# A change to a kernel

A Trainium2 kernel in Tile. Each change is traced through the code before it is run; then its result is given, and at the end why.

## The inputs

The reference program's inputs, by name, type and shape:

~~~text
L0_attn_input_tensor: float32 [8, 512, 256]
L0_attn_ln_gamma: float32 [256]
L0_attn_ln_beta: float32 [256]
L0_attn_W_in: float32 [256, 1160]
L0_attn_b_in: float32 [1160]
L0_attn_A_log: float32 [8]
L0_attn_D_skip: float32 [8]
L0_attn_dt_bias: float32 [8]
L0_attn_W_out: float32 [512, 256]
L0_attn_b_out: float32 [256]
L0_ffn_Wq: float32 [256, 256]
L0_ffn_bq: float32 [256]
L0_ffn_Wk: float32 [256, 256]
L0_ffn_bk: float32 [256]
L0_ffn_Wv: float32 [256, 256]
L0_ffn_bv: float32 [256]
L0_ffn_Wo: float32 [256, 256]
L0_ffn_bo: float32 [256]
L0_ffn_router_w: float32 [256, 1]
L0_ffn_router_b: float32 [1]
L0_ffn_W1: float32 [4, 256, 1024]
L0_ffn_b1: float32 [4, 1024]
L0_ffn_W2: float32 [4, 1024, 256]
L0_ffn_b2: float32 [4, 256]
L0_ffn_ln1_g: float32 [256]
L0_ffn_ln1_b: float32 [256]
L0_ffn_ln2_g: float32 [256]
L0_ffn_ln2_b: float32 [256]
~~~

## The kernel

This version passes the check below. Parts that the changes do not touch are left out, as marked.

~~~python
from contextlib import ExitStack
import concourse.bass as bass
import concourse.tile as tile
from concourse import mybir
from concourse.masks import make_identity, make_upper_triangular, make_lower_triangular
from concourse._compat import with_exitstack
F32 = mybir.dt.float32
FR = mybir.dt.float32r
BF = mybir.dt.bfloat16
I32 = mybir.dt.int32
AF = mybir.ActivationFunctionType
ALU = mybir.AluOpType
AX = mybir.AxisListType
P = 128
DM = 256
KD = DM // P
BATCH = 8
SEQ = 512
NC = SEQ // P
INNER = 512
STATE = 64
MH = 8
MHD = INNER // MH
PROJ = 2 * INNER + 2 * STATE + MH
AH = 16
AD = DM // AH
SLOT = 32
NG = AH * SLOT // P
GH = P // SLOT
NE = 4
DFF = 1024
NF = DFF // P
EPS = 1e-5
R_GAM = 0
R_BET = 2
R_BQ = 4
R_BK = 6
R_BV = 8
R_BIN = 10
R_ALL = 19
@with_exitstack
def mamba_attention_experts(ctx: ExitStack, tc: tile.TileContext, x, ln_g, ln_b, W_in, b_in, A_log, D_skip, dt_bias, W_out,
                            b_out, Wq, bq, Wk, bk, Wv, bv, Wo, bo, router_w, router_b, W1, b1, W2, b2, ln1_g, ln1_b, ln2_g,
                            ln2_b, out):
    nc = tc.nc
    PSUM = bass.MemoryType.PSUM
    cp = ctx.enter_context(tc.tile_pool(name="const", bufs=1))
    small = ctx.enter_context(tc.tile_pool(name="small", bufs=3))
    def const(shape, name, dtype=F32, pool=cp):
        return pool.tile(shape, dtype, tag=name, name=name)
    xv = x.rearrange("b (c p) d -> b p c d", p=P)
    ov = out.rearrange("b (c p) d -> b p c d", p=P)
    orow = out.rearrange("b s d -> (b s) d")
    NT = BATCH * NC + NE - 1
    ystack = ExitStack()
    yp = ystack.enter_context(tc.tile_pool(name="ypool", bufs=1, side="right"))
    Y = [const([P, NC, DM + 1], f"y{b}", pool=yp) for b in range(BATCH)]
    KEY = const([P, BATCH * NC], "KEY")
    ROW = const([P, BATCH * NC], "ROW", I32)
    TE, TE1, TE2, TE3 = (const([1, NT], f"TE{i}", I32) for i in range(4))
    drs = ctx.enter_context(tc.tile_pool(name="d_sorted", bufs=1, space=bass.MemoryType.DRAM))
    SX = drs.tile([NT * P, DM + 1], F32, tag="SX", name="SX")
    def Yx(b):
        return Y[b][:, :, 0:DM]
    ident = const([P, P], "ident")
    make_identity(nc, ident)
    mhalf = const([P, NC], "mhalf")
    nc.gpsimd.memset(mhalf, -0.5)
    col = const([P, R_ALL], "col")
    def bcast(vec, n, name, pool=cp):
        t = const([P, n], name, pool=pool)
        nc.scalar.dma_start(out=t, in_=vec.partition_broadcast(P))
        return t
    g1_bc = bcast(ln1_g, DM, "g1_bc")
    b1_bc = bcast(ln1_b, DM, "b1_bc")
    g2_bc = bcast(ln2_g, DM, "g2_bc")
    rb_bc = bcast(router_b, 1, "rb_bc")
    rw_bc = bcast(router_w.rearrange("d o -> (d o)"), DM, "rw_bc")
    def over_tiles(t):
        return t[:, None, :].to_broadcast([P, NC, DM])
    def moments(src, tag):
        st = small.tile([P, NC, 6], F32, tag="bn_st", name=f"st_{tag}")
        mv = small.tile([P, NC, 2], F32, tag="bn_mv", name=f"mv_{tag}")
        for c in range(NC):
            nc.vector.bn_stats(st[:, c, :], src[:, c, :])
            nc.vector.bn_aggr(mv[:, c, :], st[:, c, :])
        ve = small.tile([P, NC], F32, tag="bn_ve", name=f"ve_{tag}")
        nc.vector.tensor_scalar(ve, mv[:, :, 1], EPS, None, ALU.add)
        rstd = small.tile([P, NC], F32, tag="bn_rs", name=f"rs_{tag}")
        nc.gpsimd.tensor_tensor(rstd, ve, mhalf, ALU.pow)
        return mv, rstd
    def normalize(dst, src, tag):
        mv, rstd = moments(src, tag)
        for c in range(NC):
            nc.vector.tensor_scalar(dst[:, c, :], src[:, c, :], mv[:, c, 0:1], rstd[:, c : c + 1], ALU.subtract, ALU.mult)
    MV = const([P, BATCH, NC, 2], "MV")
# ... lines 97 to 130 stand in the diff
                    r, h, l = raw[:, k, us], hi[:, k, us], lo[:, k, us]
                    if by_head:
                        r = r.rearrange("p (h e) -> p h e", e=AD)
                        h, l = (t.rearrange("p (e h) -> p h e", e=AD) for t in (h, l))
# ... lines 135 to 170 stand in the diff
            nc.vector.scalar_tensor_tensor(dtl[:, k, :], dtw[:, k, :], g, dth[:, k, :], ALU.mult, ALU.subtract)
        SQ = [[const([P, 8, SEQ], f"sq{i}{hf}", BF, pool=wp) for hf in range(2)] for i in range(2)]
        SK = [[const([P, 8, SEQ], f"sk{i}{hf}", BF, pool=wp) for hf in range(2)] for i in range(2)]
        for i in range(2):
            for hf in range(2):
# ... lines 176 to 182 stand in the diff
        for b in range(BATCH):
            nc.gpsimd.iota(Y[b][:, :, DM : DM + 1].bitcast(I32), pattern=[[P, NC], [1, 1]], base=b * SEQ, channel_multiplier=1)
        Vw = [const([P, NC, AH, SLOT], f"Vw{i}", pool=wp) for i in range(2)]
        for v in Vw:
            nc.gpsimd.memset(v, 1.0)
# ... lines 188 to 195 stand in the diff
                    nc.vector.bn_aggr(MV[:, b, c, :], bn[:, c, :])
                ve = small.tile([P, NC], F32, tag="bn_ve", name=f"ve_x{b}")
                nc.vector.tensor_scalar(ve, MV[:, b, :, 1], EPS, None, ALU.add)
                nc.gpsimd.tensor_tensor(RS[:, b, :], ve, mhalf, ALU.pow)
                v2 = small.tile([P, NC], F32, tag="bn_v2", name=f"v2_{b}")
                nc.vector.tensor_tensor(v2, RS[:, b, :], RS[:, b, :], ALU.mult)
                nc.vector.tensor_tensor(v2, v2, MV[:, b, :, 1], ALU.mult)
                nc.vector.tensor_scalar(v2, v2, EPS, None, ALU.add)
# ... lines 204 to 210 stand in the diff
                ps = bank(ps_m, f"ps_t{b}_{k}")
                for c in range(NC):
                    nc.tensor.transpose(ps[:, c * P : (c + 1) * P], Y[b][:, c, k * P : (k + 1) * P], ident)
                hi, lo = st["x"][k]
                nc.scalar.copy(hi, ps)
                nc.vector.tensor_tensor(lo, ps, hi, ALU.subtract)
                if k == KD - 1:
                    nc.gpsimd.tensor_tensor(Yx(b), Yx(b), over_tiles(bo_bc), ALU.add)
            def project(i, hf):
                wh, wl = (Wq2, Wk2)[i]
                ps = bank(ps_m, f"ps_p{b}_{i}_{hf}")
                n = 0
                for k in range(KD):
                    for w, x in ((wh, 0), (wl, 0), (wh, 1)):
# ... lines 225 to 232 stand in the diff
                nc.gpsimd.tensor_tensor(parts[:, 2, :], rest, parts[:, 1, :], ALU.subtract)
                nc.sync.dma_start(out=st["D"][i][:, hf * P : (hf + 1) * P, :].rearrange("x p n -> p x n"), in_=parts)
            def values(cc):
                ps = bank(ps_m, f"ps_v{b}_{cc}")
                for c in range(2):
                    cs = slice((2 * cc + c) * P, (2 * cc + c + 1) * P)
                    n = 0
                    for k in range(KD):
                        for x, w in ((0, 0), (0, 1), (1, 0)):
                            nc.tensor.matmul(ps[:, c * DM : (c + 1) * DM], st["x"][k][x][:, cs], Wv2[w][:, k, :], start=n == 0, stop=n == 3 * KD - 1)
                            n += 1
                nc.scalar.copy(Vw[b % 2][:, 2 * cc : 2 * cc + 2, :, 0:AD], ps.rearrange("p (c h e) -> p c h e", c=2, e=AD))
            def steps():
                ps = bank(ps_m, f"ps_dt{b}")
                for c in range(NC):
                    n = 0
                    for k in range(KD):
                        for x, w in ((0, dth), (0, dtl), (1, dth)):
                            nc.tensor.matmul(ps[:, c * MH : (c + 1) * MH], st["x"][k][x][:, c * P : (c + 1) * P], w[:, k, :],
                                             start=n == 0, stop=n == 3 * KD - 1)
                            n += 1
                d = DTL[:, b * NC : (b + 1) * NC, :]
                nc.vector.tensor_tensor(d, ps[:, 0 : NC * MH].rearrange("p (c h) -> p c h", h=MH),
                                        R2[:, b, :, None].to_broadcast([P, NC, MH]), ALU.mult)
                nc.vector.tensor_tensor(d, d, dtb[:, None, :].to_broadcast([P, NC, MH]), ALU.add)
            def spread(i, hf):
                S = (SQ, SK)[i][b % 2][hf]
                D = st["D"][i][:, hf * P : (hf + 1) * P, :].rearrange("x (e h) n -> x e (h n)", e=AD)
# ... lines 261 to 263 left out
                else:
                    for r, n, x in ((0, 3, 0), (3, 2, 1), (5, 1, 2)):
                        src = D[x : x + 1].to_broadcast([n, AD, 8 * SEQ]) if n > 1 else D[x]
                        nc.sync.dma_start(out=S[16 * r : 16 * (r + n), :, :].rearrange("p h n -> p (h n)"), in_=src)
            return {"norm": norm, "turn": turn, "project": project, "values": values, "steps": steps, "spread": spread}
        def maxima(b):
            mx = [two.tile([P, NC, 8], F32, tag=f"mx{hf}", name=f"mx{b}_{hf}") for hf in range(2)]
            def unit(n):
                h, c = n // 4, n % 4
                ps = bank(ps_a, f"sa{b}_{n}")
                nc.tensor.matmul(ps, SQ[b % 2][h // 8][0:96, h % 8, c * P : (c + 1) * P], SK[b % 2][h // 8][0:96, h % 8, :],
                                 start=True, stop=True)
                nc.vector.tensor_reduce(mx[h // 8][:, c, h % 8 : h % 8 + 1], ps, AX.X, ALU.max, negate=True)
            def finish(hf):
                mp = two.tile([P, NC, 3, 8], BF, tag="mp", name=f"mp{b}_{hf}")
                rest = two.tile([P, NC, 8], F32, tag="mr", name=f"mr{b}_{hf}")
                nc.vector.tensor_copy(mp[:, :, 0, :], mx[hf])
                nc.vector.tensor_tensor(rest, mx[hf], mp[:, :, 0, :], ALU.subtract)
                nc.vector.tensor_copy(mp[:, :, 1, :], rest)
                nc.vector.tensor_tensor(mp[:, :, 2, :], rest, mp[:, :, 1, :], ALU.subtract)
                ps = ps_m.tile([P, 2, 512], BF, tag="bank", name=f"ps_mx{b}_{hf}")
                for c in range(NC):
                    nc.tensor.transpose(ps[0:24, 0, c * P : (c + 1) * P], mp[:, c, :, :].rearrange("p x h -> p (x h)"), identb)
                mt = two.tile([24, SEQ], BF, tag="mt", name=f"mt{b}_{hf}")
                nc.scalar.copy(mt, ps[0:24, 0, :])
                nc.sync.dma_start(out=SQ[b % 2][hf][96:99, :, :], in_=mt)
            return unit, finish
        def outputs(b):
            st = {"N": dr.tile([GH, 2, AD, NG, SEQ], F32, tag="N", name=f"N{b}"), "R": dr.tile([AH, SEQ], F32, tag="R", name=f"R{b}")}
            def scores(g, c):
                ee = three.tile([P, GH, SEQ], F32, tag="ee", name=f"ee{b}_{g}_{c}")
                steps = []
                for j in range(GH):
                    def one_head(j=j):
                        h = 4 * g + j
                        ps = bank(ps_b, f"sb{b}_{g}_{c}_{j}")
                        nc.tensor.matmul(ps, SK[b % 2][h // 8][0:99, h % 8, c * P : (c + 1) * P], SQ[b % 2][h // 8][0:99, h % 8, :],
                                         start=True, stop=True)
                        nc.scalar.activation(ee[:, j, :], ps, AF.Exp)
                    steps.append(one_head)
                return ee, steps
            def av(g, c, ee):
                if c == 0:
                    st["acc"] = bank(ps_v, f"ps_av{b}_{g}")
                acc = st["acc"]
                for j in range(GH):
                    nc.tensor.matmul(acc[j * SLOT : (j + 1) * SLOT, :], Vw[b % 2][:, c, 4 * g + j, :], ee[:, j, :],
                                     start=c == 0, stop=c == NC - 1)
                if c == NC - 1:
                    U = two.tile([P, SEQ], F32, tag="U", name=f"U{b}_{g}")
                    nc.scalar.copy(U, acc)
                    nc.sync.dma_start(out=st["N"].rearrange("j s e g n -> (j s e) g n")[:, g, :], in_=U)
            def divide():
                N, R = st["N"], st["R"]
                st["a"] = one.tile([P, KD, SEQ], F32, tag="at", name=f"at{b}")
                for s in range(2):
                    nc.sync.dma_start(out=st["a"][64 * s : 64 * s + 64, :, :], in_=N[:, 0, :, 2 * s : 2 * s + 2, :])
                den = two.tile([P, 64], F32, tag="den", name=f"den{b}")
                nc.sync.dma_start(out=den, in_=N[:, 1, 0, :, :].rearrange("j g (x n) -> j g x n", x=8))
                nc.vector.reciprocal(den, den)
                nc.sync.dma_start(out=R.rearrange("h (x n) -> (h x) n", x=8), in_=den)
                rb = one.tile([P, KD, SEQ], F32, tag="rb", name=f"rb{b}")
                for s in range(2):
                    for j in range(GH):
                        nc.sync.dma_start(out=rb[64 * s + 16 * j : 64 * s + 16 * j + 16, :, :],
                                          in_=R[4 * j + 2 * s : 4 * j + 2 * s + 2, :].partition_broadcast(16))
                for k in range(KD):
                    nc.gpsimd.tensor_tensor(st["a"][:, k, :], st["a"][:, k, :], rb[:, k, :], ALU.mult)
            def out_proj(cc):
                ps = bank(ps_m, f"ps_wo{b}_{cc}")
                for c in range(2):
                    cs = slice((2 * cc + c) * P, (2 * cc + c + 1) * P)
                    for k in range(KD):
                        nc.tensor.matmul(ps[:, c * DM : (c + 1) * DM], st["a"][:, k, cs], Wo_sb[:, k, :], start=k == 0, stop=k == KD - 1)
                y = Yx(b)[:, 2 * cc : 2 * cc + 2, :]
                nc.vector.tensor_tensor(y, y, ps.rearrange("p (c d) -> p c d", c=2), ALU.add)
            def norm():
# ... lines 341 to 428 stand in the diff
        key = KEY
        nc.vector.tensor_scalar(key, key, rb_bc[:, 0:1], None, ALU.add)
        ki, kf, up = rt([P, N], "ki", I32), rt([P, N], "kf"), rt([P, N], "up")
        nc.vector.tensor_copy(ki, key)
        nc.vector.tensor_copy(kf, ki)
        nc.vector.tensor_tensor(up, kf, key, ALU.is_gt)
        nc.vector.tensor_tensor(kf, kf, up, ALU.subtract)
        nc.vector.tensor_copy(ki, kf)
        nc.vector.tensor_scalar(ki, ki, NE - 1, None, ALU.bitwise_and)
        nc.vector.tensor_copy(kf, ki)
        oh = rt([P, NE, N], "oh")
        for e in range(NE):
            nc.vector.tensor_scalar(oh[:, e, :], kf, float(e), None, ALU.is_equal)
        below = rt([P, P], "below")
        make_upper_triangular(nc, below, val=1.0, diag=False)
        ones = rt([P, P], "ones")
        nc.gpsimd.memset(ones, 1.0)
        ps = ps_r.tile([P, 2 * P], F32, tag="rank", name="ps_rank")
# ... lines 447 to 453 left out
        for i in range(5):
            d, nxt = 1 << i, sums[i % 2]
            nc.vector.tensor_copy(nxt[:, :, 0:d], cur[:, :, 0:d])
            nc.vector.tensor_tensor(nxt[:, :, d:N], cur[:, :, d:N], cur[:, :, 0 : N - d], ALU.add)
            cur = nxt
        ti, tf, base = rt([P, NE], "ti", I32), rt([P, NE], "tf"), rt([P, NE + 1], "base")
        nc.vector.tensor_scalar(tf, cur[:, :, N - 1], float(P - 1), None, ALU.add)
# ... lines 461 to 464 left out
        for e in range(NE):
            nc.vector.tensor_tensor(base[:, e + 1 : e + 2], base[:, e : e + 1], tf[:, e : e + 1], ALU.add)
        row = rt([P, NE, N], "row")
        nc.vector.tensor_tensor(row, cur, count, ALU.subtract)
        nc.vector.tensor_tensor(row, row, ps[:, 0:P].rearrange("p (e t) -> p e t", e=NE), ALU.add)
        nc.vector.scalar_tensor_tensor(row, base[:, 0:NE, None].to_broadcast([P, NE, N]), float(P), row, ALU.mult, ALU.add)
        nc.vector.tensor_tensor(row, row, oh, ALU.mult)
        rowf = rt([P, N], "rowf")
        nc.vector.tensor_tensor(row[:, 0:2, :], row[:, 0:2, :], row[:, 2:4, :], ALU.add)
        nc.vector.tensor_tensor(rowf, row[:, 0, :], row[:, 1, :], ALU.add)
        nc.vector.tensor_copy(ROW, rowf)
        it, te, ge = rt([1, NT], "it"), rt([1, NT], "te"), rt([1, NT], "ge")
        nc.gpsimd.iota(TE, pattern=[[1, NT]], base=0, channel_multiplier=0)
        nc.vector.tensor_copy(it, TE)
        nc.vector.tensor_scalar(te, it, base[0:1, 1:2], None, ALU.is_ge)
        for e in (2, 3):
            nc.vector.tensor_scalar(ge, it, base[0:1, e : e + 1], None, ALU.is_ge)
            nc.vector.tensor_tensor(te, te, ge, ALU.add)
        nc.vector.tensor_copy(TE, te)
        nc.vector.tensor_scalar(TE2, te, float(DM), None, ALU.mult)
        nc.vector.tensor_scalar(TE1, te, float(DFF), None, ALU.mult)
        nc.vector.tensor_scalar(TE3, te, float(DFF * KD), None, ALU.mult)
        for b in range(BATCH):
            for c in range(NC):
                t = b * NC + c
# ... lines 490 to 549 stand in the diff
        NW = PROJ - MH
        NTL = NW // P
        raw = const([P, KD, NW], "W_raw", pool=one)
        nc.sync.dma_start(out=raw, in_=W_in.rearrange("(k p) n -> p k n", p=P)[:, :, 0:NW])
        W_out_sb = const([P, INNER // P, DM], "W_out_sb", pool=wp)
        nc.sync.dma_start(out=W_out_sb, in_=W_out.rearrange("(k p) n -> p k n", p=P))
# ... lines 556 to 562 stand in the diff
            nc.vector.scalar_tensor_tensor(Wl[:, k, :], raw[:, k, :], g, Wh[:, k, :], ALU.mult, ALU.subtract)
        ps = bank(ps_mm, "ps_bias")
        for t in range(NTL):
            for k in range(KD):
                nc.tensor.matmul(ps[:, t : t + 1], raw[:, k, t * P : (t + 1) * P], col[:, R_BET + k : R_BET + k + 1],
                                 start=k == 0, stop=k == KD - 1)
        bias = const([P, NTL], "bias", pool=wp)
        nc.vector.tensor_tensor(bias, ps[:, 0:NTL], col[:, R_BIN : R_BIN + NTL], ALU.add)
        TN = BATCH * NC
        mean, r1 = MV.rearrange("p b c t -> p (b c) t")[:, :, 0], RS.rearrange("p b c -> p (b c)")
        r12, s1, s2 = (const([P, TN], s, pool=wp) for s in ("r12", "s1", "s2"))
        nc.vector.tensor_tensor(r12, r1, R2.rearrange("p b c -> p (b c)"), ALU.mult)
        nc.vector.tensor_scalar(s1, r1, 1.0, None, ALU.add)
        nc.vector.tensor_tensor(s2, r1, mean, ALU.mult)
        KE = 82
        neg = const([64, 64], "neg", pool=one)
        make_lower_triangular(nc, neg, val=-1e30, diag=False)
        d16 = const([P, MH], "d16", pool=one)
        nc.vector.tensor_tensor(d16, ident[:, 64:72], ident[:, 72:80], ALU.add)
        ER = [const([P, MH, 64], f"ER{i}", FR, pool=wp) for i in range(6)]
        sel = const([P, 1], "sel", pool=one)
        nc.vector.tensor_tensor(sel, ident[:, 80:81], ident[:, 81:82], ALU.add)
        LE = [const([P, NC, 2, P], f"LE{i}", FR, pool=wp) for i in range(2)]
        SL = [const([P, NC, 2, STATE], f"SL{i}", pool=wp) for i in range(2)]
        for t in ER:
            nc.vector.tensor_copy(t[64:128], d16[64:128, :, None].to_broadcast([64, MH, 64]))
            nc.vector.tensor_copy(t[0:64], neg[:, None, :].to_broadcast([64, MH, 64]))
        for t in LE:
            nc.vector.tensor_copy(t.rearrange("p c u s -> p (c u s)"), sel.to_broadcast([P, NC * 2 * P]))
            for c in range(NC):
                nc.vector.tensor_copy(t[0:64, c, 0, 0:64], ident[0:64, 0:64])
                nc.vector.tensor_copy(t[0:64, c, 1, 64:128], ident[0:64, 0:64])
        for t in SL:
            for c in range(NC):
                nc.gpsimd.tensor_copy(t[64:128, c, 0, :], ident[64:128, 64:128])
                nc.gpsimd.tensor_copy(t[0:64, c, 1, :], ident[0:64, 0:64])
        D_bc = bcast(D_skip, MH, "D_bc", one)
        dcol = const([P, 4], "dcol", pool=wp)
        for u in range(2):
            nc.vector.tensor_copy(dcol[64 * u : 64 * u + 64, :], D_bc[64 * u : 64 * u + 64, u::2])
        st = {b: {} for b in range(BATCH)}
        def load(b):
            s = st[b]
            xt = two.tile([P, NC, DM], F32, tag="x", name=f"x{b}")
            nc.sync.dma_start(out=xt, in_=xv[b])
            s["xh"] = one.tile([P, NC, DM], F32, tag="xh", name=f"xh{b}")
            s["xr"] = two.tile([P, NC, DM], F32, tag="xr", name=f"xr{b}")
            for c in range(NC):
                t = b * NC + c
                nc.vector.tensor_scalar(s["xh"][:, c, :], xt[:, c, :], mean[:, t : t + 1], r12[:, t : t + 1], ALU.subtract, ALU.mult)
                nc.vector.tensor_scalar(s["xr"][:, c, :], xt[:, c, :], s1[:, t : t + 1], s2[:, t : t + 1], ALU.mult, ALU.subtract)
            nc.gpsimd.tensor_tensor(s["xr"], s["xr"], over_tiles(ob_bc), ALU.add)
            src = DLOG[1].rearrange("x (t h) s -> x h t s", h=MH)[:, :, b * NC : (b + 1) * NC, :]
            for x in range(2):
                for u in range(2):
                    us = slice(64 * u, 64 * u + 64)
                    nc.sync.dma_start(out=LE[b % 2][64 + 8 * x : 72 + 8 * x, :, u, us].bitcast(F32), in_=src[x, :, :, us])
        def turn(b, k):
            s = st[b]
            ps = bank(ps_mm, f"ps_u{b}_{k}")
            for c in range(NC):
                nc.tensor.transpose(ps[:, c * P : (c + 1) * P], s["xh"][:, c, k * P : (k + 1) * P], ident)
            hi, lo = (one.tile([P, SEQ], FR, tag=f"u{i}{k}", name=f"u{i}{k}_{b}") for i in "hl")
            nc.scalar.copy(hi, ps)
            nc.vector.tensor_tensor(lo, ps, hi, ALU.subtract)
            s["u", k] = hi, lo
        def project(b, t):
            s = st[b]
            ps = bank(ps_mm, f"ps_p{b}_{t}")
            i = 0
            for k in range(KD):
                hi, lo = s["u", k]
                for w, u in ((Wh, hi), (Wl, hi), (Wh, lo)):
# ... lines 636 to 638 left out
            if t < 4:
                if t == 0:
                    s["z"] = two.tile([P, 4, SEQ], F32, tag="z", name=f"z{b}")
                nc.scalar.activation(s["z"][:, t, :], ps, AF.Identity, bias=bc)
            elif t < 8:
                if t == 4:
                    s["xs"] = two.tile([P, 4, SEQ], F32, tag="xs", name=f"xs{b}")
# ... lines 646 to 660 left out
        def xtok(b, c):
# ... lines 662 to 669 left out
            s["xd", c] = two.tile([P, 4, P], F32, tag="xd", name=f"xd{b}_{c}")
            nc.gpsimd.tensor_tensor(s["xd", c], s["xs"][:, :, c * P : (c + 1) * P],
                                    dcol[:, :, None].to_broadcast([P, 4, P]), ALU.mult)
        cnt = [0]
        def decay(b, i):
# ... lines 675 to 692 left out
        def step(b, i):
# ... lines 694 to 696 left out
            xh, mm, ed = s["XH", i], s["m", i], s["ed", i]
# ... lines 698 to 750 left out
    with ExitStack() as p2:
        wp = p2.enter_context(tc.tile_pool(name="w2", bufs=1, reuse_waits='tile'))
        two = p2.enter_context(tc.tile_pool(name="e_two", bufs=2, reuse_waits='tile'))
        three = p2.enter_context(tc.tile_pool(name="e_three", bufs=3, reuse_waits='tile'))
        ps_h = p2.enter_context(tc.tile_pool(name="ps_h", bufs=3, reuse_waits='tile', space=PSUM))
        ps_y = p2.enter_context(tc.tile_pool(name="ps_y", bufs=2, reuse_waits='tile', space=PSUM))
        ps_t = p2.enter_context(tc.tile_pool(name="ps_t", bufs=3, reuse_waits='tile', space=PSUM))
        def bank(pool, name):
            return pool.tile([P, 512], F32, tag="bank", name=name)
        def split_weights(name, view, rows):
            hi = const([P, NE, rows * (DFF * KD // rows)], f"{name}_h", FR, pool=wp)
            lo = const([P, NE, rows * (DFF * KD // rows)], f"{name}_l", FR, pool=wp)
            for e in range(NE):
                raw = two.tile([P, DFF * KD], F32, tag="raw", name=f"{name}_raw{e}")
# ... lines 765 to 776 left out
        def load(t):
# ... lines 778 to 782 left out
            xh = two.tile([P, DM], FR, tag="xh", name=f"xh{t}")
            xl = two.tile([P, DM], FR, tag="xl", name=f"xl{t}")
# ... lines 785 to 801 left out
        def turn(t, h):
            hh = two.tile([P, DFF], FR, tag="hh", name=f"hh{t}")
            hl = two.tile([P, DFF], FR, tag="hl", name=f"hl{t}")
# ... lines 805 to 813 left out
        def second(t, xs, hh, hl, off):
# ... lines 815 to 825 left out
            st = small.tile([P, 6], F32, tag="e_st", name=f"st_e{t}")
# ... lines 827 to 837 left out
        xs, xh, xl = load(0)
        h, off = first(0, xs, xh, xl)
        for t in range(NT):
            if t + 1 < NT:
                nxt = load(t + 1)
            hh, hl = turn(t, h)
# ... lines 844 to 853 left out
def kernel(**inputs):
# ... lines 855 to 858 left out
    arrays, args = {}, []
    for name in _INS:
        a = _np.ascontiguousarray(inputs[name])
        arrays[f"in_{name}_dram"] = a
        args.append(nc.dram_tensor(f"in_{name}_dram", a.shape, mybir.dt.from_np(a.dtype), kind="ExternalInput").ap())
    for i, (shape, dtype) in enumerate(_OUTS):
        dt = mybir.dt.from_np(_np.dtype(dtype))
        args.append(nc.dram_tensor(f"out_{i}_dram", shape, dt, kind="ExternalOutput").ap())
# ... lines 867 to 871 left out
~~~

## The check

Each version is built for the chip and then run in the instruction-level simulator with its race detector on. The run must end, and the outputs must be finite and agree with the reference within bounds. A version can fail by a data race, a semaphore race, a deadlock, NaN or inf, wrong values, a read of memory that it has not written, or a refusal by the build. The simulator fills memory that was never written with NaN and refuses most reads of bytes that still belong to an earlier tile. Tile gives a tile its slot at its first write; tiles of one tag take their slots in the order in which the code first writes them, while other ready work may be reordered; a deadlock over slots is found when the kernel is built. The race detector takes semaphore waits and drains, with what follows from them, as order. Queue order serves between TensorE's matmuls and transposes, except in the row-tile case below; on another engine it does not order a compute instruction's write after an earlier compute instruction's read, whatever the distance. It also counts as data races, when nothing orders them, two engines on one PSUM bank and 32-partition quadrant, reads included; two matmuls from different row tiles of one tiling mode into one bank and quadrant; and two Pool instructions in which different Q7 cores both read or both write the same 16 partitions, the cores being counted from each operand's start partition. A wait on an engine's compute instruction covers its earlier compute instructions. Most reads of SBUF or PSUM bytes last written under another tensor's name are refused, padding included.

## Change 1, to the kernel above

~~~diff
--- before.py
+++ after.py
@@ -97,34 +97,34 @@
     RS = const([P, BATCH, NC], "RS")
     R2 = const([P, BATCH, NC], "R2")
     DTL = const([P, BATCH * NC, MH], "DTL")
+    DLOG = [drs.tile([2, BATCH * NC * MH, P], F32, tag=f"DLOG{i}", name=f"DLOG{i}") for i in range(2)]
     with ExitStack() as p1:
-        wp = p1.enter_context(tc.tile_pool(name="aw", bufs=1))
+        ew = p1.enter_context(tc.tile_pool(name="a_ew", bufs=1))
+        eone = p1.enter_context(tc.tile_pool(name="a_eone", bufs=1))
+        etwo = p1.enter_context(tc.tile_pool(name="a_etwo", bufs=2))
+        wp = p1.enter_context(tc.tile_pool(name="a_w", bufs=1))
         one = p1.enter_context(tc.tile_pool(name="a_one", bufs=1))
         two = p1.enter_context(tc.tile_pool(name="a_two", bufs=2))
         three = p1.enter_context(tc.tile_pool(name="a_three", bufs=3))
         dr = p1.enter_context(tc.tile_pool(name="a_dram", bufs=2, space=bass.MemoryType.DRAM))
-        ps_a = p1.enter_context(tc.tile_pool(name="ps_a", bufs=2, space=PSUM))
+        ps_a = p1.enter_context(tc.tile_pool(name="ps_a", bufs=3, space=PSUM))
         ps_b = p1.enter_context(tc.tile_pool(name="ps_b", bufs=2, space=PSUM))
-        ps_v = p1.enter_context(tc.tile_pool(name="ps_v", bufs=2, space=PSUM))
+        ps_v = p1.enter_context(tc.tile_pool(name="ps_v", bufs=1, space=PSUM))
         ps_m = p1.enter_context(tc.tile_pool(name="ps_m", bufs=2, space=PSUM))
         def bank(pool, name):
             return pool.tile([P, 512], F32, tag="bank", name=name)
-        rows = two.tile([R_ALL, P], F32, tag="k1", name="rows")
-        nc.gpsimd.memset(rows, 0.0)
-        nc.scalar.dma_start(out=rows[R_GAM : R_GAM + KD, :], in_=ln_g.rearrange("(k p) -> k p", p=P))
-        nc.scalar.dma_start(out=rows[R_BET : R_BET + KD, :], in_=ln_b.rearrange("(k p) -> k p", p=P))
-        nc.scalar.dma_start(out=rows[R_BIN : R_BIN + PROJ // P, :], in_=b_in[0 : PROJ - MH].rearrange("(k p) -> k p", p=P))
-        for r0, vec in ((R_BQ, bq), (R_BK, bk)):
-            for k in range(KD):
-                nc.scalar.dma_start(out=rows[r0 + k : r0 + k + 1, :],
-                                    in_=vec[k * P : (k + 1) * P].rearrange("(h e) -> e h", e=AD))
-        nc.scalar.dma_start(out=rows[R_BV : R_BV + KD, :].rearrange("k (s x) -> k s x", s=2),
-                            in_=bv.rearrange("(s k x) -> k s x", s=2, k=KD))
-        def split_weight(w, name, scale=1.0, by_head=False):
-            raw = two.tile([P, KD, DM], F32, tag="raw", name=f"raw_{name}")
+        def load_x(b):
+            t = etwo.tile([P, NC, DM], F32, tag="x", name=f"x{b}")
+            nc.sync.dma_start(out=t, in_=xv[b])
+            return t
+        first_x = load_x(0)
+        def raw_weight(w, name):
+            raw = etwo.tile([P, KD, DM], F32, tag="raw", name=f"raw_{name}")
             nc.sync.dma_start(out=raw, in_=w.rearrange("(k p) n -> p k n", p=P))
-            hi = const([P, KD, DM], f"{name}_h", FR, pool=wp)
-            lo = const([P, KD, DM], f"{name}_l", FR, pool=wp)
+            return raw
+        def split_weight(raw, name, scale=1.0, by_head=False):
+            hi = const([P, KD, DM], f"{name}_h", FR, pool=ew)
+            lo = const([P, KD, DM], f"{name}_l", FR, pool=ew)
             for k in range(KD):
                 for u in range(2):
                     us = slice(u * P, (u + 1) * P)
@@ -135,36 +135,48 @@
                     nc.scalar.activation(h, r, AF.Copy, scale=scale)
                     nc.vector.scalar_tensor_tensor(l, r, scale, h, ALU.mult, ALU.subtract)
             return hi, lo
-        Wq2 = split_weight(Wq, "Wq", AD**-0.5, True)
-        Wk2 = split_weight(Wk, "Wk", 1.0, True)
-        Wv2 = split_weight(Wv, "Wv")
+        raw_q, raw_k = raw_weight(Wq, "Wq"), raw_weight(Wk, "Wk")
+        rows = const([R_ALL, P], "rows", pool=ew)
+        for r0, vec in ((R_BQ, bq), (R_BK, bk)):
+            for k in range(KD):
+                nc.scalar.dma_start(out=rows[r0 + k : r0 + k + 1, :],
+                                    in_=vec[k * P : (k + 1) * P].rearrange("(h e) -> e h", e=AD))
+        nc.scalar.dma_start(out=rows[R_GAM : R_GAM + KD, :], in_=ln_g.rearrange("(k p) -> k p", p=P))
+        nc.scalar.dma_start(out=rows[R_BET : R_BET + KD, :], in_=ln_b.rearrange("(k p) -> k p", p=P))
+        nc.scalar.dma_start(out=rows[R_BIN : R_BIN + PROJ // P, :], in_=b_in[0 : PROJ - MH].rearrange("(k p) -> k p", p=P))
+        nc.scalar.dma_start(out=rows[R_BV : R_BV + KD, :].rearrange("k (s x) -> k s x", s=2),
+                            in_=bv.rearrange("(s k x) -> k s x", s=2, k=KD))
+        ps = bank(ps_m, "ps_col")
+        nc.tensor.transpose(ps[:, 0:R_ALL], rows, ident[0:R_ALL, 0:R_ALL])
+        nc.vector.tensor_copy(col, ps[:, 0:R_ALL])
+        nc.vector.tensor_scalar(col[:, R_BQ : R_BQ + KD], col[:, R_BQ : R_BQ + KD], AD**-0.5, None, ALU.mult)
+        Wq2 = split_weight(raw_q, "Wq", AD**-0.5, True)
+        Wk2 = split_weight(raw_k, "Wk", 1.0, True)
+        Wv2 = split_weight(raw_weight(Wv, "Wv"), "Wv")
         Wo_sb = const([P, KD, DM], "Wo_sb", pool=wp)
         Wo_v = Wo.rearrange("(s k j e) n -> s j e k n", s=2, k=KD, j=GH)
         for s in range(2):
             nc.sync.dma_start(out=Wo_sb[64 * s : 64 * s + 64, :, :], in_=Wo_v[s])
         bo_bc = bcast(bo, DM, "bo_bc", wp)
-        dtw = const([P, KD, MH], "dtw", pool=wp)
+        dtw = const([P, KD, MH], "dtw", pool=ew)
         nc.sync.dma_start(out=dtw, in_=W_in.rearrange("(k p) n -> p k n", p=P)[:, :, PROJ - MH : PROJ])
-        dtb = bcast(b_in[PROJ - MH : PROJ], MH, "dtb", wp)
-        dtb2 = bcast(dt_bias, MH, "dtb2", wp)
-        ps = bank(ps_m, "ps_col")
-        nc.tensor.transpose(ps[:, 0:R_ALL], rows, ident[0:R_ALL, 0:R_ALL])
-        nc.vector.tensor_copy(col, ps[:, 0:R_ALL])
-        nc.vector.tensor_scalar(col[:, R_BQ : R_BQ + KD], col[:, R_BQ : R_BQ + KD], AD**-0.5, None, ALU.mult)
-        bvr = two.tile([P, KD, P], F32, tag="raw", name="bvr")
+        dtb = bcast(b_in[PROJ - MH : PROJ], MH, "dtb", ew)
+        dtb2 = bcast(dt_bias, MH, "dtb2", ew)
+        A_bc = bcast(A_log, MH, "A_bc", ew)
+        bvr = etwo.tile([P, KD, P], F32, tag="raw", name="bvr")
         nc.vector.tensor_copy(bvr, col[:, R_BV : R_BV + KD, None].to_broadcast([P, KD, P]))
         ps = bank(ps_m, "ps_bo")
         for k in range(KD):
             nc.tensor.matmul(ps[:, 0:DM], bvr[:, k, :], Wo_sb[:, k, :], start=k == 0, stop=k == KD - 1)
         nc.vector.tensor_tensor(bo_bc, bo_bc, ps[:, 0:DM], ALU.add)
-        dtr = two.tile([P, KD, P], F32, tag="raw", name="dtr")
+        dtr = etwo.tile([P, KD, P], F32, tag="raw", name="dtr")
         nc.vector.tensor_copy(dtr, col[:, R_BET : R_BET + KD, None].to_broadcast([P, KD, P]))
         ps = bank(ps_m, "ps_dtb")
         for k in range(KD):
             nc.tensor.matmul(ps[:, 0:MH], dtr[:, k, :], dtw[:, k, :], start=k == 0, stop=k == KD - 1)
         nc.vector.tensor_tensor(dtb, dtb, dtb2, ALU.add)
         nc.vector.tensor_tensor(dtb, dtb, ps[:, 0:MH], ALU.add)
-        dth, dtl = (const([P, KD, MH], f"dt{s}", FR, pool=wp) for s in "hl")
+        dth, dtl = (const([P, KD, MH], f"dt{s}", FR, pool=ew) for s in "hl")
         for k in range(KD):
             g = col[:, R_GAM + k : R_GAM + k + 1]
             nc.scalar.activation(dth[:, k, :], dtw[:, k, :], AF.Copy, scale=g)
@@ -176,7 +188,7 @@
                 nc.gpsimd.memset(SK[i][hf][96:128, :, :], 1.0)
         identb = const([P, P], "identb", BF, pool=wp)
         nc.vector.tensor_copy(identb, ident)
-        zrow = const([P, DM + 1], "zrow", pool=wp)
+        zrow = etwo.tile([P, DM + 1], F32, tag="raw", name="zrow")
         nc.gpsimd.memset(zrow, 0.0)
         nc.gpsimd.memset(zrow[:, DM : DM + 1].bitcast(I32), 1 << 20)
         nc.sync.dma_start(out=SX.rearrange("(t p) d -> p t d", p=P), in_=zrow[:, None, :].to_broadcast([P, NT, DM + 1]))
@@ -188,8 +200,7 @@
         def prepare(b):
             st = {}
             def norm():
-                x = two.tile([P, NC, DM], F32, tag="x", name=f"x{b}")
-                nc.sync.dma_start(out=x, in_=xv[b])
+                x = load_x(b) if b else first_x
                 bn = small.tile([P, NC, 6], F32, tag="bn_st", name=f"st_x{b}")
                 for c in range(NC):
                     nc.vector.bn_stats(bn[:, c, :], x[:, c, :])
@@ -204,7 +215,7 @@
                 nc.gpsimd.tensor_tensor(R2[:, b, :], v2, mhalf, ALU.pow)
                 for c in range(NC):
                     nc.vector.tensor_scalar(Yx(b)[:, c, :], x[:, c, :], MV[:, b, c, 0:1], RS[:, b, c : c + 1], ALU.subtract, ALU.mult)
-                st["x"] = [(one.tile([P, SEQ], FR, tag=f"xh{k}", name=f"xh{b}_{k}"), one.tile([P, SEQ], FR, tag=f"xl{k}", name=f"xl{b}_{k}"))
+                st["x"] = [(eone.tile([P, SEQ], FR, tag=f"xh{k}", name=f"xh{b}_{k}"), eone.tile([P, SEQ], FR, tag=f"xl{k}", name=f"xl{b}_{k}"))
                            for k in range(KD)]
                 st["D"] = [dr.tile([3, DM, SEQ], BF, tag=f"D{i}", name=f"D{b}_{i}") for i in range(2)]
             def turn(k):
@@ -225,8 +236,8 @@
                         nc.tensor.matmul(ps, w[:, k, hf * P : (hf + 1) * P], st["x"][k][x], start=n == 0, stop=n == 3 * KD - 1)
                         n += 1
                 r = (R_BQ, R_BK)[i] + hf
-                parts = two.tile([P, 3, SEQ], BF, tag="qp", name=f"qp{b}_{i}_{hf}")
-                rest = two.tile([P, SEQ], F32, tag="qr", name=f"qr{b}_{i}_{hf}")
+                parts = etwo.tile([P, 3, SEQ], BF, tag="qp", name=f"qp{b}_{i}_{hf}")
+                rest = etwo.tile([P, SEQ], F32, tag="qr", name=f"qr{b}_{i}_{hf}")
                 nc.scalar.activation(parts[:, 0, :], ps, AF.Identity, bias=col[:, r : r + 1])
                 nc.vector.scalar_tensor_tensor(rest, ps, col[:, r : r + 1], parts[:, 0, :], ALU.add, ALU.subtract)
                 nc.scalar.copy(parts[:, 1, :], rest)
@@ -341,88 +352,110 @@
                 normalize(Yx(b), Yx(b), f"a{b}")
                 nc.gpsimd.tensor_tensor(Yx(b), Yx(b), over_tiles(g1_bc), ALU.mult)
                 nc.gpsimd.tensor_tensor(Yx(b), Yx(b), over_tiles(b1_bc), ALU.add)
-                prod = two.tile([P, DM], F32, tag="raw", name=f"prod{b}")
+                prod = one.tile([P, DM], F32, tag="prod", name=f"prod{b}")
                 for c in range(NC):
                     nc.vector.scalar_tensor_tensor(prod, Yx(b)[:, c, :], 1.0, rw_bc, ALU.mult, ALU.mult,
                                                    accum_out=KEY[:, b * NC + c : b * NC + c + 1])
             return {"scores": scores, "av": av, "divide": divide, "out_proj": out_proj, "norm": norm}
-        def run_prepare(b, which):
-            p = PREP[b]
-            if which == 0:
-                p["norm"]()
-            elif which in (1, 2):
-                p["turn"](which - 1)
-            elif which in (3, 4, 5, 6):
-                i, hf = ((0, 0), (1, 0), (0, 1), (1, 1))[which - 3]
-                p["project"](i, hf)
-            elif which in (7, 8):
-                p["values"](which - 7)
-                if which == 8:
-                    p["steps"]()
-            elif which in (9, 10):
+        def decays():
+            TM = BATCH * NC * MH
+            nc.scalar.activation(A_bc, A_bc, AF.Exp)
+            nc.vector.tensor_scalar(A_bc, A_bc, -1.0, None, ALU.mult)
+            triU = etwo.tile([P, P], F32, tag="raw", name="triU")
+            make_upper_triangular(nc, triU, val=1.0, diag=True)
+            nc.gpsimd.memset(triU[0:64, 64:128], 0.0)
+            xd = DTL.rearrange("p t h -> p (t h)")
+            pair = [etwo.tile([P, NC, TM], F32, tag="x", name=f"decay{i}") for i in range(2)]
+            n, e, u, d = (pair[0][:, i, :] for i in range(4))
+            m, ln, a = (pair[1][:, i, :] for i in range(3))
+            nc.vector.scalar_tensor_tensor(n, xd, -1.0, xd, ALU.mult, ALU.min)
+            nc.scalar.activation(e, n, AF.Exp)
+            nc.vector.tensor_scalar(u, e, 1.0, None, ALU.add)
+            nc.vector.tensor_scalar(d, u, -1.0, None, ALU.add)
+            nc.vector.tensor_scalar(m, d, 0.0, None, ALU.is_equal)
+            nc.scalar.activation(ln, u, AF.Ln)
+            nc.vector.tensor_tensor(ln, ln, m, ALU.add)
+            nc.vector.tensor_tensor(d, d, m, ALU.add)
+            nc.vector.reciprocal(d, d)
+            nc.vector.tensor_tensor(ln, ln, d, ALU.mult)
+            nc.vector.tensor_tensor(ln, ln, e, ALU.mult)
+            nc.vector.scalar_tensor_tensor(u, xd, 0.0, ln, ALU.max, ALU.add)
+            nc.vector.tensor_tensor(a.rearrange("p (t h) -> p t h", h=MH), u.rearrange("p (t h) -> p t h", h=MH),
+                                    A_bc[:, None, :].to_broadcast([P, BATCH * NC, MH]), ALU.mult)
+            nc.vector.tensor_scalar(u, u, 1e-38, None, ALU.max)
+            nc.scalar.activation(ln, u, AF.Ln)
+            parts = [etwo.tile([P, 2, 2, P], FR, tag="qp", name=f"dpart{i}") for i in range(2)]
+            for g in range(2):
+                gs = slice(g * P, (g + 1) * P)
+                ps = bank(ps_m, f"ps_d{g}")
+                nc.tensor.matmul(ps[:, 0:P], a[:, gs], triU, start=True, stop=True)
+                nc.tensor.transpose(ps[:, P : 2 * P], ln[:, gs], ident)
+                own = etwo.tile([P, 2, P], F32, tag="qr", name=f"own{g}")
+                nc.vector.tensor_copy(own[:, 0, :], ps[:, 0:P])
+                nc.vector.tensor_tensor(own[:, 1, :], ps[:, P : 2 * P], own[:, 0, :], ALU.subtract)
                 for i in range(2):
-                    p["spread"](i, which - 9)
-        PREP = {b: prepare(b) for b in range(BATCH)}
-        OUTP = {}
-        for which in range(11):
-            run_prepare(0, which)
-        for which in range(7):
-            run_prepare(1, which)
-        unit, finish = maxima(0)
-        for n in range(64):
-            unit(n)
-            if n == 31:
-                finish(0)
-        finish(1)
-        for which in range(9, 11):
-            run_prepare(1, which)
-        for which in range(7, 9):
-            run_prepare(1, which)
+                    nc.scalar.copy(parts[i][:, 0, g, :], own[:, i, :])
+                    nc.vector.tensor_tensor(parts[i][:, 1, g, :], own[:, i, :], parts[i][:, 0, g, :], ALU.subtract)
+            for i in range(2):
+                for x in range(2):
+                    nc.sync.dma_start(out=DLOG[i][x].rearrange("(g r) t -> r g t", g=2), in_=parts[i][:, x, :, :].bitcast(F32))
+        made = {}
+        def part(make, b):
+            if (make, b) not in made:
+                made[make, b] = make(b)
+            return made[make, b]
+        NGR = BATCH * NG
+        LAG = 3
+        todo = {}
+        def at(s, f, *args):
+            todo.setdefault(max(s, -LAG), []).append(lambda: f(*args))
         for b in range(BATCH):
-            o = OUTP[b] = outputs(b)
-            unit, finish = maxima(b + 1) if b + 1 < BATCH else (None, None)
-            todo = {}
-            if b + 2 < BATCH:
-                for which in range(7):
-                    todo.setdefault(1 + which, []).append(lambda w=which: run_prepare(b + 2, w))
-                todo.setdefault(8, []).append(lambda: run_prepare(b + 2, 9))
-                todo.setdefault(16, []).append(lambda: run_prepare(b + 2, 10))
-                for w in (7, 8):
-                    todo.setdefault(16, []).append(lambda w=w: run_prepare(b + 2, w))
-            if b:
-                po = OUTP[b - 1]
-                todo.setdefault(0, []).append(po["divide"])
-                todo.setdefault(9, []).append(lambda: po["out_proj"](0))
-                todo.setdefault(10, []).append(lambda: po["out_proj"](1))
-                todo.setdefault(11, []).append(po["norm"])
-            prev = None
-            for i in range(16):
-                for f in todo.get(i, []):
-                    f()
-                g, c = i // 4, i % 4
-                ee, steps = o["scores"](g, c)
+            s0 = NG * b
+            p, o = ({n: (lambda *a, m=m, b=b, n=n: part(m, b)[n](*a)) for n in names} for m, names in (
+                (prepare, ("norm", "turn", "project", "values", "steps", "spread")), (outputs, ("divide", "out_proj", "norm"))))
+            at(s0 - 8, p["norm"])
+            at(s0 - 7, p["turn"], 0)
+            at(s0 - 7, p["turn"], 1)
+            at(s0 - 7, p["project"], 0, 0)
+            at(s0 - 7, p["project"], 1, 0)
+            at(s0 - 6, p["spread"], 0, 0)
+            at(s0 - 6, p["spread"], 1, 0)
+            at(s0 - 6, p["project"], 0, 1)
+            at(s0 - 6, p["project"], 1, 1)
+            at(s0 - 3, p["values"], 0)
+            at(s0 - 4, p["spread"], 0, 1)
+            at(s0 - 4, p["spread"], 1, 1)
+            at(s0 - 3, p["values"], 1)
+            at(s0 - 3, p["steps"])
+            if b == BATCH - 1:
+                at(s0 - 2, decays)
+            at(s0 + 5, o["divide"])
+            at(s0 + 6, o["out_proj"], 0)
+            at(s0 + 7, o["out_proj"], 1)
+            at(s0 + 7, o["norm"])
+        prev = None
+        for s in range(-LAG, NGR + 4):
+            for f in todo.get(s, []):
+                f()
+            ag = s + LAG
+            for c in range(NC):
+                if 0 <= s < NGR:
+                    ee, steps = part(outputs, s // NG)["scores"](s % NG, c)
                 for j in range(GH):
-                    steps[j]()
-                    if unit is not None:
-                        unit(4 * i + j)
+                    if 0 <= s < NGR:
+                        steps[j]()
+                    if ag < NGR:
+                        part(maxima, ag // NG)[0](16 * (ag % NG) + 4 * c + j)
                 if prev is not None:
-                    o["av"](*prev)
-                prev = (g, c, ee)
-                if unit is not None and i == 7:
-                    finish(0)
-            o["av"](*prev)
-            if unit is not None:
-                finish(1)
-            for f in todo.get(16, []):
-                f()
-        o = OUTP[BATCH - 1]
-        o["divide"]()
-        o["out_proj"](0)
-        o["out_proj"](1)
-        o["norm"]()
+                    part(outputs, prev[0])["av"](*prev[1:])
+                    prev = None
+                if 0 <= s < NGR:
+                    prev = (s // NG, s % NG, c, ee)
+            if ag < NGR and ag % 2:
+                part(maxima, ag // NG)[1]((ag % NG) // 2)
     with ExitStack() as pr:
-        rp = pr.enter_context(tc.tile_pool(name="route", bufs=1))
-        ps_r = pr.enter_context(tc.tile_pool(name="ps_r", bufs=1, space=PSUM))
+        rp = pr.enter_context(tc.tile_pool(name="route", bufs=1, side="right", reuse_waits="tile"))
+        ps_r = pr.enter_context(tc.tile_pool(name="ps_r", bufs=1, space=PSUM, side="right", reuse_waits="tile"))
         N = BATCH * NC
         def rt(shape, name, dtype=F32):
             return const(shape, f"r_{name}", dtype, pool=rp)
@@ -490,60 +523,12 @@
                 nc.gpsimd.indirect_dma_start(out=SX[:, :], out_offset=bass.IndirectOffsetOnAxis(ap=ROW[:, t : t + 1], axis=0),
                                              in_=Y[b][:, c, :], in_offset=None)
     ystack.close()
-    drl = ctx.enter_context(tc.tile_pool(name="d_decay", bufs=1, space=bass.MemoryType.DRAM))
-    DLOG = [drl.tile([2, BATCH * NC * MH, P], F32, tag=f"DLOG{i}", name=f"DLOG{i}") for i in range(2)]
-    with ExitStack() as pd:
-        dp = pd.enter_context(tc.tile_pool(name="decay", bufs=1, reuse_waits="tile"))
-        ps_d = pd.enter_context(tc.tile_pool(name="ps_d", bufs=2, space=PSUM, reuse_waits="tile"))
-        TM = BATCH * NC * MH
-        def dtile(name, dtype=F32, shape=None):
-            return const(shape or [P, TM], f"d_{name}", dtype, pool=dp)
-        A_bc = bcast(A_log, MH, "A_bc", dp)
-        nc.scalar.activation(A_bc, A_bc, AF.Exp)
-        nc.vector.tensor_scalar(A_bc, A_bc, -1.0, None, ALU.mult)
-        triU = dtile("triU", shape=[P, P])
-        make_upper_triangular(nc, triU, val=1.0, diag=True)
-        nc.gpsimd.memset(triU[0:64, 64:128], 0.0)
-        xd = DTL.rearrange("p t h -> p (t h)")
-        n, e, u, d, m, ln = (dtile(s) for s in ("n", "e", "u", "d", "m", "ln"))
-        nc.vector.scalar_tensor_tensor(n, xd, -1.0, xd, ALU.mult, ALU.min)
-        nc.scalar.activation(e, n, AF.Exp)
-        nc.vector.tensor_scalar(u, e, 1.0, None, ALU.add)
-        nc.vector.tensor_scalar(d, u, -1.0, None, ALU.add)
-        nc.vector.tensor_scalar(m, d, 0.0, None, ALU.is_equal)
-        nc.scalar.activation(ln, u, AF.Ln)
-        nc.vector.tensor_tensor(ln, ln, m, ALU.add)
-        nc.vector.tensor_tensor(d, d, m, ALU.add)
-        nc.vector.reciprocal(d, d)
-        nc.vector.tensor_tensor(ln, ln, d, ALU.mult)
-        nc.vector.tensor_tensor(ln, ln, e, ALU.mult)
-        nc.vector.scalar_tensor_tensor(u, xd, 0.0, ln, ALU.max, ALU.add)
-        a = dtile("a")
-        nc.vector.tensor_tensor(a.rearrange("p (t h) -> p t h", h=MH), u.rearrange("p (t h) -> p t h", h=MH),
-                                A_bc[:, None, :].to_broadcast([P, BATCH * NC, MH]), ALU.mult)
-        nc.vector.tensor_scalar(u, u, 1e-38, None, ALU.max)
-        nc.scalar.activation(ln, u, AF.Ln)
-        parts = [dtile(f"part{i}", FR, [P, 2, 2, P]) for i in range(2)]
-        for g in range(2):
-            gs = slice(g * P, (g + 1) * P)
-            ps = ps_d.tile([P, 2, P], F32, tag="d", name=f"ps_d{g}")
-            nc.tensor.matmul(ps[:, 0, :], a[:, gs], triU, start=True, stop=True)
-            nc.tensor.transpose(ps[:, 1, :], ln[:, gs], ident)
-            own = dtile(f"own{g}", shape=[P, 2, P])
-            nc.vector.tensor_copy(own[:, 0, :], ps[:, 0, :])
-            nc.vector.tensor_tensor(own[:, 1, :], ps[:, 1, :], own[:, 0, :], ALU.subtract)
-            for i in range(2):
-                nc.scalar.copy(parts[i][:, 0, g, :], own[:, i, :])
-                nc.vector.tensor_tensor(parts[i][:, 1, g, :], own[:, i, :], parts[i][:, 0, g, :], ALU.subtract)
-        for i in range(2):
-            for x in range(2):
-                nc.sync.dma_start(out=DLOG[i][x].rearrange("(g r) t -> r g t", g=2), in_=parts[i][:, x, :, :].bitcast(F32))
     with ExitStack() as p1:
         def sb(name, bufs):
             return p1.enter_context(tc.tile_pool(name=name, bufs=bufs, reuse_waits="tile"))
         def psum(name, bufs):
             return p1.enter_context(tc.tile_pool(name=name, bufs=bufs, space=PSUM, reuse_waits="tile"))
-        wp, one, two, three, five = sb("b_w", 1), sb("b_one", 1), sb("b_two", 2), sb("b_three", 3), sb("b_five", 5)
+        ew, one, wp, two, three, five = sb("b_ew", 1), sb("b_one", 1), sb("b_w", 1), sb("b_two", 2), sb("b_three", 3), sb("b_five", 5)
         ps_mm, ps_e, ps_g, ps_y, ps_s = psum("ps_mm", 3), psum("ps_e", 2), psum("ps_g", 1), psum("ps_y", 1), psum("ps_s", 1)
         def bank(pool, name):
             return pool.tile([P, 512], F32, tag="bank", name=name)
@@ -556,7 +541,7 @@
         ob_bc = bcast(b_out, DM, "ob_bc", wp)
         l2_bc = bcast(ln2_b, DM, "l2_bc", one)
         nc.vector.tensor_tensor(ob_bc, ob_bc, l2_bc, ALU.add)
-        Wh, Wl = (const([P, KD, NW], f"W_in_{s}", FR, pool=wp) for s in "hl")
+        Wh, Wl = (const([P, KD, NW], f"W_in_{s}", FR, pool=ew) for s in "hl")
         for k in range(KD):
             g = col[:, R_GAM + k : R_GAM + k + 1]
             nc.scalar.activation(Wh[:, k, :], raw[:, k, :], AF.Copy, scale=g)
~~~

### Trace

1. Hunks in order.
 - Setup: `DLOG` moves to pool `drs`. Pools are split into `a_ew`, `a_eone`, `a_etwo`, `a_w`, and others. `ps_a` goes 2→3 and `ps_v` 2→1. `rows` loses its memset, `x0` is loaded early, and raw weights move to `etwo` tag `raw`.
 - Weights: the `col` transpose is earlier, `A_bc` is added to `ew`, and `bvr`/`dtr` move to `etwo`.
 - `zrow`: from a constant to a `raw` tile.
 - `prepare`: `x` through `load_x`, `xh/xl` in `eone`, `qp/qr` in `etwo`.
 - Loop: `prod` gets its own tag, `decays()` is new, and the schedule is one table over `s` from -3 to 35.
 - Route: pools go to `side="right"` with `reuse_waits="tile"`.
 - Phase b: the old decay block is removed, and `Wh/Wl` move to `ew`.

2. `rows` without its memset: is each of the 19 rows written before the transpose? GAM writes 0–1, BET 2–3, BQ 4–5, BK 6–7, BV 8–9. BIN writes `PROJ // P` = 1160 // 128 = 9 rows, 10–18. Each row gets 128 elements; BV writes 2×2×64. The transpose reads `rows` [19,128], all written under that name.

3. PSUM and SBUF. Banks are 3+2+1+2 = 8, the whole of PSUM. SBUF in phase a changes by: `rows` 512 instead of 2×512 (-512), `zrow` gone (-1028), `A_bc` +32, `prod` +1024. The other tiles only change pool. The net is about -484 bytes, so padding aside the sum shrinks.

4. Tag `raw`, two slots. First writes are q, k, v, bvr, dtr, zrow, triU. `raw_weight(Wv, "Wv")` is evaluated after `Wq2` and `Wk2` are split, so its wait on q's slot points backwards. `zrow` (1028 bytes of 2048) is memset over its full width before its DMA reads it. `triU` takes dtr's slot, long finished. `bvr` and `dtr` read `col`, which is now written earlier.

5. Tag `x`: `x0` is first written by `first_x`, then x1..x7, then decay0 and decay1. `prepare(7)` runs `norm` at s = 20; decays run at s = 26. Both slots are free by then. Only slices n,e,u,d and m,ln,a are read, and each is written first. The unwritten fourth slice of `pair[1]` is never read.

6. `st["x"]` has one buffer. Does turn(b+1) come before the last reader of b? For b, `values` and `steps` are at 4b-3; turn(b+1) is at 4(b+1)-7 = 4b-3 too. The list in `todo` is filled in order of b, so `values(0)`, `values(1)`, `steps` of b precede the turn of b+1. At the clamped s = -3, all of b=0 comes first, then norm, turns and two projects of b=1. For b=7, turn is at 21 and steps(6) at 21, appended earlier. No wait on a slot points forward.

7. SQ/SK halves, index `b % 2`. `spread(·,0)` of b runs at 4b-6. Scores of b-2 use half 0 for g=0,1 at s = 4b-8, 4b-7. `spread(·,1)` runs at 4b-4; half 1 was last read at 4b-5. First trip with a conflict: b=2, spread half 0 at s=2, while scores(0) read it at 0 and 1. Last: b=7, spreads at 22 and 24, b=5 scores at 20,21 and 22,23. The code order is right each time, and Tile orders the accesses from it. The project that feeds each spread writes the same half of D: `project(·,0)` at 4b-7, `project(·,1)` at 4b-6, spread after each. Lines 261–263 are left out; they are unchanged.

8. Maxima. `ag = s + 3`, unit index 16g+4c+j, so h = 4g+c and chunk j. After g=1, units 0..31 are done, giving heads 0..7, and `(ag % NG) // 2` = 0 calls finish(0) at s = 4b-2. After g=3, finish(1) runs at s = 4b. Scores of b read half 0 from 4b and half 1 from 4b+2. Rows 96:99 are thus written before they are read. Units of b start at 4b-3 on half 0 (spread at 4b-6) and 4b-1 on half 1 (spread at 4b-4). For b=0 the spreads are in the todo of s=-3, which runs before the first unit. Rows 96:99 of b-2 were last read for half 0 at 4b-7.

9. `Vw[b % 2]`: values at 4b-3. The last `av` of b-2 trails by one chunk: scores end at s=4b-5, c=3, and its av is at s=4b-4, c=0. It precedes the rewrite. For b=0, `values` runs at -3, before the first `av` at s=0, c=1.

10. `av` and `ps_v` with one buffer. The next `acc` is written first at `av(g+1,0)`, after `U` copied the old one in `av(g,3)`. `prev` is cleared after use, so the last `av` runs once at s=32, c=0. `ee` has three slots and at most two live tiles. The new wait makes TensorE wait for the ACT copy, which needs only earlier matmuls and a `U` slot that an earlier store frees, so no cycle forms.

11. Divide at 4b+5: U of g=3 is stored at 4b+4, c=0. N is fully written. out_proj runs at 4b+6 and 4b+7; the next divide writes `at` at 4b+9. N(b) is first written at s=4b+1, while N(b-2) was last read at 4b-3. For b=7 the steps are 33, 34, 35, and the loop ends with s=35. Nothing is dropped.

12. `decays` at s=26 follows `steps(7)` at 25, so all 32 chunks of DTL are written. `qp` holds `parts` of 2048 bytes in slots of 3072, and `qr` holds `own` of 1024 in 2048; the last projects were at s=22. `parts[i]` is written for both x and both g before the DMA. PSUM: matmul into columns 0:128 and transpose into 128:256 of one bank. If the transpose clears the bits, the skill's PSUM page says bits go but data stays, and the matmul is a finished single-instruction group. Operands are full-partition, K=128, so the row tile does not change. The Pool work for `triU` starts at partition 0, so no Q7 core shift arises against the neighbouring Pool work, `tensor_tensor` starting at 0.

13. The lambdas bind `m=m, b=b, n=n` at creation, and `at` binds `f` and `args` per call, so no late binding picks a wrong batch. `part` makes each prepare, maxima and outputs once.

14. Route on the right: `ypool` is still open there and `pr` closes before `ystack.close()`, so the right stack unwinds in order. KEY, ROW and TE live in `cp`. `ps_r` is one bank after the eight are released. The waits that went with the removed default-mode route pool are replaced by per-tile waits; the kept phase-b pools, already `reuse_waits="tile"`, take reused space in this way. How the builder treats `side="right"` on PSUM is not shown; it carries a small risk.

15. Phase b: `Wh/Wl` change pool with bytes unchanged. `DLOG` is read through the same handles and is written in phase a under Tile's tracking.

16. Weighing: no certain fault and no possible race was found. The riskiest access is turn(b+1) rewriting the single-buffer `xh/xl` in the same step as the values of b; it is closed by `todo.setdefault(max(s, -LAG), []).append(...)` filled in order of b. The residue is pool reuse on the right side. The forecast is that the version passes.

Verdict before the run: it passes the check (chance of passing: 84 in 100).

### Result

The version passed the check.

## Why change 1 passed

A near version deadlocked:

~~~text
DeadlockException: Deadlock detected!
Tile x6_3564 (needed by I-3565, InstDMACopy from kernel.py::118) is waiting for a slot of tag 'x' of pool 'a_etwo' (bufs=2); all of that tag's slots are held by x4_2096, x5_2830.
Tile xh2_0_713 (needed by I-724, InstTensorCopy from kernel.py::226) is waiting for a slot of tag 'xh0' of pool 'a_eone' (bufs=1); all of that tag's slots are held by xh1_0_441.
Tile xh2_1_715 (needed by I-731, InstTensorCopy from kernel.py::226) is waiting for a slot of tag 'xh1' of pool 'a_eone' (bufs=1); all of that tag's slots are held by xh1_1_443.
[cut]
~~~

From that version to this one:

~~~diff
--- before.py
+++ after.py
@@ -415,6 +415,6 @@
                 (prepare, ("norm", "turn", "project", "values", "steps", "spread")), (outputs, ("divide", "out_proj", "norm"))))
             at(s0 - 8, p["norm"])
-            at(s0 - 8, p["turn"], 0)
-            at(s0 - 8, p["turn"], 1)
+            at(s0 - 7, p["turn"], 0)
+            at(s0 - 7, p["turn"], 1)
             at(s0 - 7, p["project"], 0, 0)
             at(s0 - 7, p["project"], 1, 0)
~~~

The easiest place to break is the single-buffer `xh`/`xl` pair in `a_eone`. `values(b)` and `steps(b)` read it at step 4b-3. `turn(b+1)` rewrites it at 4(b+1)-7 = 4b-3 as well, and since `todo` is filled in order of b, the readers are appended first. `at(s0 - 7, p["turn"], 0)` and its twin keep that.

The near version differs only there: `s0 - 8` puts `turn(b+1)` at 4b-4, one step before those readers. For b=1, `turn(2)` lands at s=0 and `values(1)` at s=1. The message matches: `xh2_0_713` and `xh2_1_715` wait for slots held by `xh1_0_441` and `xh1_1_443`.

Likely closure of the cycle: the two turns fill both `ps_m` banks with transposes, and these stay held until the copies into `xh` and the subtractions into `xl` finish. `values(1)`, which must finish before the old `xh` is released, needs a `ps_m` bank later in code order. The message is cut before any `ps_m` entry. The wait of `x6_3564` behind x4 and x5 is likely a consequence.

The deciding rule, slots given at first write in code order within a tag, comes from the check's text.

On a chip. No chip run of this version is shown, and a pass in the simulator leaves that open.

The trace in hindsight. The forecast was right. Step 6 decided it: it placed `values`, `steps` and the next turn all at 4b-3 and settled their order by b; step 16 rightly named this the riskiest access. Step 6 did not mention that both turns also occupy the two `ps_m` banks, which likely makes an early turn a cycle and not merely a stall. Step 14 rested on unseen builder behaviour for `side="right"`, and step 7 noted left-out lines; the pass settles both for the checker only.

To carry over. When a schedule table moves the writer of a single-buffer tile, check that every reader of the previous tile is issued first, counting same-step order and any shared PSUM slots the early writer holds while those readers still need one.
